# A change to a kernel

A Trainium2 kernel in Tile. Each change is traced through the code before it is run; then its result is given, and at the end why.

## The inputs

From the reference program:

~~~python
kernel_name = 'mk_seq_postln_d1_jaxref_r4_4b3da6'
~~~

The reference program's inputs, by name, type and shape:

~~~text
L0_attn_x: float32 [8, 512, 256]
L0_attn_Wq: float32 [256, 256]
L0_attn_bq: float32 [256]
L0_attn_Wk: float32 [256, 256]
L0_attn_bk: float32 [256]
L0_attn_Wv: float32 [256, 256]
L0_attn_bv: float32 [256]
L0_attn_Wg: float32 [256, 256]
L0_attn_bg: float32 [256]
L0_attn_Wo: float32 [256, 256]
L0_attn_bo: float32 [256]
L0_ffn_gate_w: float32 [16, 256]
L0_ffn_w1: float32 [16, 256, 128]
L0_ffn_w2: float32 [16, 128, 256]
L0_ffn_w3: float32 [16, 256, 128]
L0_ffn_ws1: float32 [256, 256]
L0_ffn_ws2: float32 [256, 256]
L0_ffn_ws3: float32 [256, 256]
~~~

## The kernel

This version passes the check below. Parts that the changes do not touch are left out, as marked.

~~~python
import contextlib
from contextlib import ExitStack
import concourse.bass as bass
import concourse.tile as tile
from concourse import mybir
from concourse.masks import make_identity
from concourse._compat import with_exitstack
FP = mybir.dt.float32
FR = mybir.dt.float32r
BF = mybir.dt.bfloat16
I32 = mybir.dt.int32
U32 = mybir.dt.uint32
AF = mybir.ActivationFunctionType
ALU = mybir.AluOpType
AX = mybir.AxisListType
ET = mybir.EngineType
P = 128
EPS = 1e-5
TOPK = 4
NGROUPS = 4
TOPK_GROUPS = 2
HDIM = 16
ROW = 268
PARTS = ((0, 1, 2, 3, 4, 5), (6, 7))
BANKS = dict(pa=2, pt=2, ph=2, pat=1, py=1)
ACC = ("xraw", "g", "xb", "q", "xe", "xe", "k", "v")
RATES = (0.9, 1.0, 0.5, 0.5, 1.0)
EARLY = 1
KEY = (3, 5)
TAIL = 2
EPACE = (1, 2, 3, 3, 3, 3, 3, 3)
BY_ACT = (4, 4)
WARM = 20
SILU = (True, True)
RCHUNK = 8
class Stream:
    def __init__(self, steps):
        self.steps, self.done = steps, False
    def pull(self, time):
        got = 0.0
        while got < time and not self.done:
            try:
                got += next(self.steps)
            except StopIteration:
                self.done = True
        return got
def weave(main, *others):
    owed = [0.0] * len(others)
    while not main.done:
        took = main.pull(1.0)
        for i, (stream, share) in enumerate(others):
            owed[i] += took * share
            if owed[i] > 0:
                owed[i] -= stream.pull(owed[i])
@with_exitstack
def kernel_body(
    ctx: ExitStack,
    tc: tile.TileContext,
    x: bass.AP,
    Wq: bass.AP,
    bq: bass.AP,
    Wk: bass.AP,
    bk: bass.AP,
    Wv: bass.AP,
    bv: bass.AP,
    Wg: bass.AP,
    bg: bass.AP,
    Wo: bass.AP,
    bo: bass.AP,
    gate_w: bass.AP,
    w1: bass.AP,
    w2: bass.AP,
    w3: bass.AP,
    ws1: bass.AP,
    ws2: bass.AP,
    ws3: bass.AP,
    xT: bass.AP,
    out: bass.AP,
):
    nc = tc.nc
    B, S, D = x.shape
    E, _, I = w1.shape
    SI = ws1.shape[1]
    NT = S // P
    KC = D // P
    SC = SI // P
    GS = E // NGROUPS
    assert S == 512 and D == 256 and I == P and SI == 256
    const = ctx.enter_context(tc.tile_pool(name="const", bufs=1))
    wk = ctx.enter_context(tc.tile_pool(name="wk", bufs=1))
    small = ctx.enter_context(tc.tile_pool(name="small", bufs=2))
    moe = ctx.enter_context(tc.tile_pool(name="moe", bufs=2))
    dram = ctx.enter_context(tc.tile_pool(name="dram", bufs=1, space=bass.MemoryType.DRAM))
    psum = ctx.enter_context(tc.tile_pool(name="psum", bufs=1, space=bass.MemoryType.PSUM))
    def ct(name, shape, dt=FP, tag=None):
        return const.tile(shape, dt, tag=tag or name, name=name)
    ident = ct("ident", [P, P])
# ... lines 98 to 100 left out
    low_f = wk.tile([P, P], FP, tag="rq", name="low_f")
# ... lines 102 to 121 left out
    before = ct("before", [P, NGROUPS, NGROUPS])
# ... lines 123 to 127 left out
    upto = ct("upto", [P, E, E], BF)
    nc.gpsimd.memset(upto, 1.0)
    nc.gpsimd.affine_select(
        out=upto, in_=upto, compare_op=ALU.is_ge, fill=0.0, base=0,
        pattern=[[1, E], [-1, E]], channel_multiplier=0,
    )
    def counted(name, pattern, base, mult, n):
        i = wk.tile([P, n], I32, tag="rq", name=name + "_i")
        nc.gpsimd.iota(i, pattern=pattern, base=base, channel_multiplier=mult)
        f = ct(name, [P, n])
        nc.vector.tensor_copy(f, i)
        return f
    index = counted("index", [[1, E]], 0, 0, E)
    limit_g = ct("limit_g", [P, NGROUPS])
    nc.vector.tensor_scalar(
        limit_g, index[:, 0:NGROUPS], float(TOPK_GROUPS - (NGROUPS - 1)), None, ALU.add
    )
    lane = counted("lane", [[0, 1]], 0, 1, 1)
    second = ct("second", [P, 1])
    nc.vector.tensor_scalar(second, lane, 1.0, None, ALU.min)
    sign = ct("sign", [P, 1])
    nc.vector.tensor_scalar(sign, second, -2.0, 1.0, ALU.mult, ALU.add)
    def split(dst_hi, dst_lo, raw, lo_engine):
        nc.scalar.copy(dst_hi, raw)
        lo_engine.tensor_tensor(dst_lo, raw, dst_hi.bitcast(FP), ALU.subtract)
    def halves(name, parts, width, engine, stage, tag=None):
        raw = wk.tile([P, KC, width], FP, tag=stage, name=f"{name}_raw", bufs=1)
        at = 0
        for src in parts:
            n = src.shape[1]
            nc.sync.dma_start(
                out=raw[:, :, at : at + n], in_=src.rearrange("(c p) n -> p c n", p=P)
            )
            at += n
        hi = ct(name + "_h", [P, KC, width], FR, tag=tag and tag + "_h")
        lo = ct(name + "_l", [P, KC, width], FR, tag=tag and tag + "_l")
        split(hi, lo, raw, engine)
        return hi, lo
    latest = {}
    def behind(ins):
        return tc.issue_after(getattr(ins, "ins", ins)) if ins else contextlib.nullcontext()
    xraws = {}
    xbs = {}
    def load_x(b: int):
        xraws[b] = wk.tile([P, KC, S], FP, tag="xraw", name=f"xraw_{b}")
        latest["x"] = nc.sync.dma_start(out=xraws[b], in_=xT[b].rearrange("(c p) s -> p c s", p=P))
    def load_xb(b: int):
        xbs[b] = wk.tile([P, NT, D], FP, tag="xb", name=f"xb_{b}")
        nc.sync.dma_start(out=xbs[b], in_=x[b].rearrange("(t p) d -> p t d", p=P))
    xsplit = {}
    def split_x(b: int, raw):
        xh = wk.tile([P, KC, S], FR, tag="xh", name=f"xh_{b}")
        xl = wk.tile([P, KC, S], FR, tag="xl", name=f"xl_{b}")
        split(xh, xl, raw, nc.vector)
        xsplit[b] = (xh, xl)
    ones2 = wk.tile([2, P], FP, tag="ek", name="ones2")
    nc.gpsimd.memset(ones2, 1.0)
    pair = ct("pair", [2, P], FR)
    nc.vector.tensor_copy(pair, ones2)
    bias = ct("bias", [2, 2 * D], FR)
    bv_diag = ct("bv_diag", [P, KC, P])
    def load_bias():
        raw = wk.tile([2, 2 * D], FP, tag="rq", name="bias_raw")
# ... lines 191 to 193 left out
        whole = wk.tile([2, 2 * D], FP, tag="q", name="bias_rest")
# ... lines 195 to 206 left out
    warm = psum.tile([P, P], FP, tag="py", name="warm", bufs=BANKS["py"])
    for _ in range(WARM):
        nc.tensor.matmul(warm, ident, ident, start=True, stop=True)
# ... lines 210 to 227 left out
    def load_experts():
        raws = {}
        for e in range(E + 1):
            if e < E:
                raw = moe.tile([P, KC, 2 * I], FP, tag="by", name=f"w13_raw{e}")
                for n, src in enumerate((w1, w3)):
                    with behind(latest["x"]):
                        nc.sync.dma_start(
                            out=raw[:, :, n * I : (n + 1) * I],
                            in_=src[e].rearrange("(c p) i -> p c i", p=P),
                        )
                raw2 = moe.tile([P, D], FP, tag="bx", name=f"w2_raw{e}", bufs=3)
                with behind(latest["x"]):
                    nc.sync.dma_start(out=raw2, in_=w2[e])
                raws[e] = (raw, raw2)
            if e > 0:
                raw, raw2 = raws.pop(e - 1)
                split(w13h[:, e - 1], w13l[:, e - 1], raw, nc.vector)
                split(w2h[:, e - 1], w2l[:, e - 1], raw2, nc.gpsimd)
            yield 1
    gwT = ct("gwT", [P, KC, E])
    def load_gate():
        gw_sb = wk.tile([E, D], FP, tag="rq", name="gw_sb")
        nc.sync.dma_start(out=gw_sb, in_=gate_w)
        pgw = pa("pgw")
        for c in range(KC):
            nc.tensor.transpose(
                pgw[:, c * E : (c + 1) * E], gw_sb[:, c * P : (c + 1) * P], ident[0:E, 0:E]
            )
        nc.vector.tensor_copy(gwT.rearrange("p c e -> p (c e)"), pgw[:, 0 : KC * E])
    x1_d = dram.tile([B, P, NT, D], FP, tag="x1_d", name="x1_d")
    parts = []
    for n, seqs in enumerate(PARTS):
        ntok = len(seqs) * S
        seg = ntok + P
        tiles = (ntok * TOPK + E * (P - 1)) // P
        tiles += tiles % 2
        parts.append(dict(
            n=n, seqs=seqs, ntok=ntok, seg=seg, tiles=tiles, none=ntok * TOPK + tiles * P,
            xs=dram.tile([E * seg + P, ROW], FP, tag=f"xs{n}", name=f"xs{n}"),
            ys=dram.tile([ntok * TOPK + tiles * P, D], FP, tag=f"ys{n}", name=f"ys{n}"),
            scattered=False, returned=False, silu=SILU[n], scale=1.0 if SILU[n] else 0.5,
        ))
    part_of = {b: p for p in parts for b in p["seqs"]}
    for p in parts:
        p["start"] = counted(f"start{p['n']}", [[p["seg"], E]], 0, 0, E)
        p["goal"] = counted(
            f"goal{p['n']}", [[P * TOPK, NT], [1, TOPK]], -p["none"], TOPK, NT * TOPK,
        )
        p["spare"] = counted(
            f"spare{p['n']}", [[P, p["tiles"]]], p["ntok"] * TOPK, 1, p["tiles"]
        )
        p["run"] = p["start"]
    empty = ct("empty", [P, ROW])
    nc.gpsimd.memset(empty, 0.0)
    nc.gpsimd.memset(empty[:, D : D + TOPK], -1.0)
    def apart(ins, part, key):
        ins = getattr(ins, "ins", ins)
        group = f"{key}{part['n']}"
        if part.get(key):
            tc.declare_no_dep(ins, group=group, reason="the rows differ")
        part[key] = True
        tc.add_to_no_dep_group(group, ins)
    def mm3(out_ap, terms, start=True):
        n = len(terms)
        for i, ((lh, ll), (rh, rl)) in enumerate(terms):
            for k, (l, r) in enumerate(((lh, rh), (lh, rl), (ll, rh))):
                nc.tensor.matmul(
                    out_ap, l, r,
                    start=(start and i == 0 and k == 0), stop=(i == n - 1 and k == 2),
                )
    def normal_scale(src, name):
        stats = small.tile([P, NT, 6], FP, tag="stats", name=f"stats{name}")
        mv = small.tile([P, NT, 2], FP, tag="mv", name=f"mv{name}")
        for t in range(NT):
            nc.vector.bn_stats(stats[:, t, :], src[:, t, :])
        for t in range(NT):
            nc.vector.bn_aggr(mv[:, t, :], stats[:, t, :])
        rstd = small.tile([P, NT], FP, tag="rstd", name=f"rstd{name}")
        nc.vector.tensor_scalar(rstd, mv[:, :, 1], EPS, None, ALU.add)
        ins = nc.gpsimd.tensor_tensor(rstd, rstd, mhalf, ALU.pow)
        return mv, rstd, ins
    def normalize(dst, src, mv, rstd, name, by_act):
        if by_act:
            shift = small.tile([P, NT], FP, tag="shift", name=f"shift{name}")
# ... lines 313 to 326 left out
    def pa(name, shape=(P, 512), tag="pa"):
        return psum.tile(list(shape), FP, tag=tag, name=name, bufs=BANKS[tag])
    state = {}
    def keys_values(b: int, t: int):
        st = state[b]
        if t == 0:
            st["k"] = wk.tile([P, NT, D], FP, tag="k", name=f"k_{b}")
            st["v"] = wk.tile([P, NT, KC, P + 1], FP, tag="v", name=f"v_{b}")
            nc.vector.memset(st["v"][:, :, :, P], 1.0)
        xh, xl = xsplit[b]
        pk = pa(f"pk_{b}_{t}")
        cols = slice(t * P, (t + 1) * P)
# ... lines 339 to 346 left out
        ek = wk.tile([P, D], FP, tag="ek", name=f"ek_{b}_{t}")
# ... lines 348 to 352 left out
        nc.vector.scalar_tensor_tensor(k, ek, 1.0, k, ALU.min, ALU.add)
    def by_feature(b: int, m: int, w, name):
        xh, xl = xsplit[b]
        ph = pa(f"{name}_{b}_{m}")
        cols = slice(m * P, (m + 1) * P)
        mm3(ph, [
            ((w[0][:, c, cols], w[1][:, c, cols]), (xh[:, c, :], xl[:, c, :]))
            for c in range(KC)
        ])
        return ph
    def gate(b: int, m: int):
        st = state[b]
        if m == 0:
            st["g"] = wk.tile([P, KC, S], FP, tag="g", name=f"g_{b}")
        pg = by_feature(b, m, wg_, "pg")
        nc.scalar.activation(
            st["g"][:, m, :], pg, AF.Tanh, bias=bg_sb[:, m : m + 1], scale=0.5
        )
    def queries(b: int, m: int):
        st = state[b]
        if m == 0:
            st["q"] = wk.tile([P, KC, S], FP, tag="q", name=f"q_{b}")
        pq = by_feature(b, m, wq_, "pq")
        q = st["q"][:, m, :]
        rq = wk.tile([P, S], FP, tag="rq", name=f"rq_{b}_{m}")
        nc.scalar.activation(q, pq, AF.Exp, bias=bq_sb[:, m : m + 1])
        nc.scalar.activation(rq, pq, AF.Relu, bias=bq_sb[:, m : m + 1])
        nc.vector.scalar_tensor_tensor(q, q, 1.0, rq, ALU.min, ALU.add)
    def keys_by_values(b: int):
        st = state[b]
# ... lines 383 to 390 left out
        total = small.tile([P, KC], FP, tag="ksum", name=f"ksum_{b}")
        nc.vector.tensor_copy(total, pkv[:, :, P])
        st["kv"] = wk.tile([P, KC, P], FP, tag="ek", name=f"kvbd_{b}")
# ... lines 394 to 403 left out
    def attend(b: int, m: int):
        st = state[b]
        if m == 0:
            st["gh"] = wk.tile([P, KC, S], FR, tag="gh", name=f"gh_{b}")
            st["gl"] = wk.tile([P, KC, S], FR, tag="gl", name=f"gl_{b}")
        pat = pa(f"pat_{b}_{m}")
        nc.tensor.matmul(pat, st["kv"][:, m, :], st["q"][:, m, :], start=True, stop=True)
        g = st["g"][:, m, :]
        nc.vector.scalar_tensor_tensor(g, g, 1.0, pat, ALU.add, ALU.mult)
        split(st["gh"][:, m, :], st["gl"][:, m, :], g, nc.vector)
    def project(b: int, t0: int):
        st, xb = state[b], xbs[b]
        gh, gl = st["gh"], st["gl"]
        po = pa(f"po_{b}_{t0}", (P, 2, D))
        for j in range(2):
            cols = slice((t0 + j) * P, (t0 + j + 1) * P)
            nc.tensor.matmul(po[:, j, :], pair, bias[:, D:], start=True, stop=False)
            mm3(po[:, j, :], [
                ((gh[:, m, cols], gl[:, m, cols]), (wo_[0][:, m, :], wo_[1][:, m, :]))
                for m in range(KC)
            ], start=False)
        nc.vector.tensor_tensor(xb[:, t0 : t0 + 2, :], po, xb[:, t0 : t0 + 2, :], ALU.add)
    def scales(b: int):
        state[b]["scales"] = normal_scale(xbs[b], f"1_{b}")
    def standard(b: int):
        st, part, xb = state[b], part_of[b], xbs[b]
        xe = wk.tile([P, NT, ROW], FP, tag="xe", name=f"xe_{b}", bufs=2)
        nc.vector.tensor_scalar(
            xe[:, :, D + TOPK : D + 2 * TOPK], part["goal"].rearrange("p (t k) -> p t k", k=TOPK),
            float(part["seqs"].index(b) * S * TOPK), None, ALU.add,
        )
        normalize(xe, xb, *st["scales"][:2], f"1_{b}", BY_ACT[0])
        st["xe"] = xe
        if b + 1 < B:
            load_xb(b + 1)
    def turn_x1(b: int):
        st, xe = state[b], state[b]["xe"]
        tag = "pt" if b in parts[0]["seqs"] else "pa"
        x1T = wk.tile([P, KC, S], FP, tag="gl" if b + 1 < B else "q", name=f"x1T_{b}")
        for c in range(KC):
            pt = pa(f"pt_{b}_{c}", tag=tag)
            for t in range(NT):
                nc.tensor.transpose(
                    pt[:, t * P : (t + 1) * P], xe[:, t, c * P : (c + 1) * P], ident
                )
            nc.scalar.copy(x1T[:, c, :], pt)
        st["x1T"] = x1T
    def score(b: int):
        st = state[b]
        x1T = st.pop("x1T")
        nc.sync.dma_start(out=x1_d[b], in_=st["xe"][:, :, 0:D])
        pl = pa(f"pl_{b}", (P, NT, E), "pat" if b in parts[0]["seqs"] else "pa")
        for t in range(NT):
            for c in range(KC):
                nc.tensor.matmul(
                    pl[:, t, :], x1T[:, c, t * P : (t + 1) * P], gwT[:, c, :],
                    start=(c == 0), stop=(c == KC - 1),
                )
        top = small.tile([P, NT], FP, tag="top", name=f"top_{b}")
        nc.vector.tensor_reduce(top, pl, AX.X, ALU.max)
        prob = small.tile([P, NT, E], FP, tag="prob", name=f"prob_{b}")
        nc.vector.tensor_tensor(
            prob, pl, top.unsqueeze(2).to_broadcast([P, NT, E]), ALU.subtract
        )
        nc.scalar.activation(prob, prob, AF.Exp)
        st["prob"] = prob
    def groups(b: int):
        st = state[b]
        prob = st["prob"]
        total = small.tile([P, NT], FP, tag="total", name=f"total_{b}")
        nc.vector.tensor_reduce(total, prob, AX.X, ALU.add)
        nc.vector.reciprocal(total, total)
        nc.vector.tensor_tensor(
            prob, prob, total.unsqueeze(2).to_broadcast([P, NT, E]), ALU.mult
        )
        G = NGROUPS
        best = small.tile([P, NT, G], FP, tag="best", name=f"best_{b}")
# ... lines 481 to 483 left out
        ge = small.tile([P, NT, G, G], FP, tag="ge", name=f"ge_{b}", bufs=1)
# ... lines 485 to 491 left out
        ahead = small.tile([P, NT, G], FP, tag="ahead", name=f"ahead_{b}")
        behind = small.tile([P, NT, G], FP, tag="behind", name=f"behind_{b}")
# ... lines 494 to 499 left out
        masked = small.tile([P, NT, E], FP, tag="masked", name=f"masked_{b}", bufs=1)
# ... lines 501 to 506 left out
    def choose(b: int):
        st = state[b]
        masked, xe = st.pop("masked"), st["xe"]
        high = small.tile([P, NT, 8], FP, tag="high", name=f"high_{b}")
        found = small.tile([P, NT, 8], U32, tag="found", name=f"found_{b}")
# ... lines 512 to 516 left out
        pick = small.tile([P, NT, TOPK, E], BF, tag="pick", name=f"pick_{b}", bufs=1)
# ... lines 518 to 521 left out
        sel = small.tile([P, NT, E], BF, tag="sel", name=f"sel_{b}")
        nc.vector.tensor_reduce(sel, pick.rearrange("p t k e -> p t e k"), AX.X, ALU.max)
        st["pick"], st["sel"] = pick, sel
    def rank(b: int):
        st, part = state[b], part_of[b]
        sel, pick, xe, prob = st.pop("sel"), st.pop("pick"), st["xe"], st.pop("prob")
# ... lines 528 to 536 left out
        each = small.tile([P, NT, TOPK, E], FP, tag="each", name=f"each_{b}", bufs=1)
        nc.vector.tensor_tensor(
            each, pick, prob.unsqueeze(2).to_broadcast([P, NT, TOPK, E]), ALU.mult
        )
        place = small.tile([P, NT, E], FP, tag="rankd", name=f"place_{b}", bufs=1)
        nc.vector.tensor_tensor(
            place, pr[:, 0:NT, :], part["run"].unsqueeze(1).to_broadcast([P, NT, E]), ALU.add
        )
        half = small.tile([P, NT, TOPK], FP, tag="half", name=f"half_{b}")
        nc.vector.tensor_reduce(half, each, AX.X, ALU.add)
        run = small.tile([P, E], FP, tag="run", name=f"run_{b}")
        nc.vector.tensor_tensor(run, pr[:, NT, :], part["run"], ALU.add)
        part["run"] = run
        nc.vector.tensor_scalar(
            xe[:, :, D + 2 * TOPK : ROW], half, part["scale"], None, ALU.mult
        )
        nc.vector.tensor_tensor(
            each, pick, place.unsqueeze(2).to_broadcast([P, NT, TOPK, E]), ALU.mult
        )
        slot_f = small.tile([P, NT, TOPK], FP, tag="slot_f", name=f"slot_f_{b}")
        nc.vector.tensor_reduce(slot_f, each, AX.X, ALU.add)
        slot = small.tile([P, NT, TOPK], I32, tag="slot", name=f"slot_{b}")
        nc.vector.tensor_copy(slot, slot_f)
        st["slot"] = slot
    def dispatch(b: int, t: int):
        st, part = state[b], part_of[b]
        for k in range(TOPK):
            with behind(
                state[b + 1]["scales"][2] if b + 1 in state and t > 0 else None
            ):
                ins = nc.gpsimd.indirect_dma_start(
                    out=part["xs"][:, :],
                    out_offset=bass.IndirectOffsetOnAxis(
                        ap=st["slot"][:, t, k : k + 1], axis=0
                    ),
                    in_=st["xe"][:, t, :], in_offset=None,
                )
            apart(ins, part, "scattered")
        if t == NT - 1:
            part["sent"] = b
    def next_x(b: int):
        xsplit.pop(b)
        if b + 1 < B:
            split_x(b + 1, xraws.pop(b + 1))
        if b + 2 < B:
            load_x(b + 2)
    shared_w = {}
    def load_shared():
        for name, parts, tag in (("ws13", (ws1, ws3), "wa"), ("ws2", (ws2,), "wg")):
            hi, lo = (
                ct(f"{name}_{h}", [P, KC, len(parts) * D], FR, tag=f"{tag}_{h}") for h in "hl"
            )
            for i, src in enumerate(parts):
                raw = wk.tile([P, KC, D], FP, tag="rq", name=f"{name}_raw{i}")
                nc.sync.dma_start(out=raw, in_=src.rearrange("(c p) n -> p c n", p=P))
                cols = slice(i * D, (i + 1) * D)
                split(hi[:, :, cols], lo[:, :, cols], raw, nc.vector)
            shared_w[name] = (hi, lo)
    def attention():
        weights_in = load_experts()
        due = 0
        for b in range(B + 2):
            if b < B:
                state[b] = {}
            for step, seq, args, cost in (
                (keys_values, b, (0,), 1300),
                (rank, b - 2, (), 300),
                (keys_values, b, (1,), 1300),
                (dispatch, b - 2, (0,), 0),
                (project, b - 1, (0,), 1300),
                (project, b - 1, (2,), 1300),
                (scales, b - 1, (), 0),
                (dispatch, b - 2, (1,), 0),
                (dispatch, b - 2, (2,), 0),
                (dispatch, b - 2, (3,), 0),
                (keys_values, b, (2,), 1300),
                (keys_values, b, (3,), 1300),
                (gate, b, (0,), 1300),
                (gate, b, (1,), 1300),
                (standard, b - 1, (), 0),
                (turn_x1, b - 1, (), 900),
                (queries, b, (0,), 1300),
                (score, b - 1, (), 1700),
                (queries, b, (1,), 1300),
                (groups, b - 1, (), 0),
                (next_x, b, (), 0),
                (keys_by_values, b, (), 1700),
                (choose, b - 1, (), 0),
                (attend, b, (0,), 850),
                (attend, b, (1,), 850),
            ):
                if 0 <= seq < B:
                    step(seq, *args)
                    if seq == B - 1 and step is gate and args == (1,):
                        load_shared()
                    if seq == B - 1 and step in (next_x, scales):
                        state[step] = True
                if step is gate and seq == 0 and args == (1,):
                    load_gate()
                if cost:
                    yield cost
                    due += cost * EPACE[min(b, B - 1)]
                    while due > 20000:
                        due -= 20000
                        next(weights_in, None)
    def experts(part):
        silu = part["silu"]
        n, seg, J = part["n"], part["seg"], part["tiles"]
        run = part["run"]
        st = part["start"]
        U = J // 2
        run_i = small.tile([P, E], I32, tag="run_i", name=f"run_i{n}", bufs=1)
        nc.vector.tensor_copy(run_i, run)
        cnt = small.tile([P, E], FP, tag="cnt", name=f"cnt{n}", bufs=1)
        nc.vector.tensor_tensor(cnt, run, st, ALU.subtract)
        cnt_i = small.tile([P, E], I32, tag="cnt_i", name=f"cnt_i{n}", bufs=1)
        nc.vector.tensor_scalar(cnt_i, cnt, float(P - 1), None, ALU.add)
        nc.vector.tensor_scalar(cnt_i, cnt_i, 7, None, ALU.logical_shift_right)
        full = small.tile([P, E], FP, tag="full", name=f"full{n}", bufs=1)
        nc.vector.tensor_copy(full, cnt_i)
        pre = small.tile([P, E, E], BF, tag="pick", name=f"pre{n}", bufs=1)
# ... lines 658 to 660 left out
        upto_n = small.tile([P, E], FP, tag="upto_n", name=f"upto_n{n}", bufs=1)
        nc.vector.tensor_reduce(upto_n, pre, AX.X, ALU.add)
        rest = small.tile([P, E], FP, tag="rest", name=f"rest{n}", bufs=1)
        nc.vector.tensor_scalar(rest, full, -1.0, float(seg // P), ALU.mult, ALU.add)
        diag = wk.tile([P, 2, J], FP, tag="rq", name=f"diag{n}")
        for h in range(2):
            at = small.tile([P, 1], FP, tag="at", name=f"lane{n}_{h}", bufs=4)
            nc.vector.tensor_scalar(at, lane, float(h * U), None, ALU.add)
            place = small.tile([P, 2], FP, tag="place", name=f"place{n}_{h}", bufs=2)
            junk = small.tile([P, E], FP, tag="junk", name=f"junk{n}_{h}", bufs=1)
            for i, summed in enumerate((ones_f[:, 0:E], rest)):
                nc.vector.scalar_tensor_tensor(
                    junk, upto_n, at, summed, ALU.is_le, ALU.mult,
                    accum_out=place[:, i : i + 1],
                )
            nc.vector.tensor_scalar(place[:, 0:1], place[:, 0:1], float(E - 1), None, ALU.min)
            nc.vector.tensor_scalar(
                place[:, 1:2], place[:, 1:2], at, float(E * seg // P), ALU.add, ALU.min
            )
            for i in range(2):
                nc.vector.tensor_scalar(
                    diag[:, i, h * U : (h + 1) * U], ident[:, 0:U], place[:, i : i + 1],
                    None, ALU.mult,
                )
        pd = pa(f"pd{n}", (P, 2, J))
        nc.tensor.matmul(pd, ones_f, diag, start=True, stop=True)
        expert = small.tile([P, J], FP, tag="expert", name=f"expert{n}", bufs=1)
        nc.vector.tensor_copy(expert, pd[:, 0, :])
        table = small.tile([P, 2, J], I32, tag="table", name=f"table{n}", bufs=1)
        nc.vector.tensor_copy(table[:, 0, :], pd[:, 0, :])
        nc.vector.tensor_scalar(table[:, 1, :], pd[:, 1, :], float(P), None, ALU.mult)
        yield 100
        def numbers(ap, engine, top, why):
            _, got = nc.values_load_multi_w_load_instructions(
                ap, engines=(engine,), min_val=0, max_val=top,
                skip_runtime_bounds_check_because=why,
            )
            return got
        ins = nc.sync.dma_start(out=part["xs"][E * seg : E * seg + P, :], in_=empty)
# ... lines 700 to 710 left out
        def fetch(u):
# ... lines 712 to 718 left out
            xes[u] = moe.tile([P, 2, ROW], FP, tag="bx", name=f"bx{n}_{u}", bufs=3)
# ... lines 720 to 723 left out
        def turn(u):
            xe = xes[u]
            pt = pa(f"ptb{n}_{u}", (P, 2, KC, P), "pt")
            for i in range(2):
                for c in range(KC):
                    nc.tensor.transpose(pt[:, i, c, :], xe[:, i, c * P : (c + 1) * P], ident)
            xh = moe.tile([P, 2, KC, P], FR, tag="bxh", name=f"bxh{n}_{u}", bufs=2)
            nc.scalar.copy(xh, pt)
            xl = moe.tile([P, 2, KC, P], FR, tag="bxl", name=f"bxl{n}_{u}", bufs=2)
            nc.vector.tensor_tensor(xl, pt, xh.bitcast(FP), ALU.subtract)
            hs[u] = (xh, xl)
        def pick_w(w, e, c=None):
            a = w[:, bass.ds(e, 1)] if c is None else w[:, bass.ds(e, 1), c, :]
            return a.rearrange("p e n -> p (e n)")
        def inner(u):
# ... lines 739 to 749 left out
            hit = small.tile(both, FP, tag="hit", name=f"hit{n}_{u}", bufs=3)
# ... lines 751 to 753 left out
            got = small.tile([P, 2, 2, TOPK], FP, tag="got", name=f"got{n}_{u}", bufs=3)
# ... lines 755 to 758 left out
            at = small.tile([P, 2, 2], FP, tag="at", name=f"at{n}_{u}", bufs=4)
            nc.vector.tensor_reduce(at, got, AX.X, ALU.add)
            to = small.tile([P, 2], I32, tag="to", name=f"to{n}_{u}", bufs=12)
# ... lines 762 to 772 left out
            a = moe.tile([P, 2, I], FP, tag="ba", name=f"ba{n}_{u}", bufs=2)
# ... lines 774 to 783 left out
        def turn_a(u):
            a, to = acts.pop(u)
            pt = pa(f"patb{n}_{u}", (P, 2, P), "pat")
            for i in range(2):
                nc.tensor.transpose(pt[:, i, :], a[:, i, :], ident)
            ah = moe.tile([P, 2, P], FR, tag="bah", name=f"bah{n}_{u}", bufs=2)
            nc.scalar.copy(ah, pt)
            al = moe.tile([P, 2, P], FR, tag="bal", name=f"bal{n}_{u}", bufs=2)
            nc.vector.tensor_tensor(al, pt, ah.bitcast(FP), ALU.subtract)
            aTs[u] = (ah, al, to)
        def outer(u):
            ah, al, to = aTs.pop(u)
            py = pa(f"py{n}_{u}", (P, 2, D), "py")
            for i in range(2):
                e = picks.pop(2 * u + i)
                mm3(py[:, i, :], [
                    ((ah[:, i, :], al[:, i, :]), (pick_w(w2h, e), pick_w(w2l, e)))
                ])
            y = moe.tile([P, 2, D], FP, tag="by", name=f"by{n}_{u}")
            nc.scalar.copy(y, py)
            for i in range(2):
                ins = nc.gpsimd.indirect_dma_start(
                    out=part["ys"][:, :],
                    out_offset=bass.IndirectOffsetOnAxis(ap=to[:, i : i + 1], axis=0),
                    in_=y[:, i, :], in_offset=None,
                )
                apart(ins, part, "returned")
            latest["returned"] = ins
        for u in range(U + 3):
            for v in (range(0, 2) if u == 0 else (u + 1,)):
                if v < U:
                    fetch(v)
            if u < U:
                turn(u)
            if 0 <= u - 1 < U:
                inner(u - 1)
            yield 1300
            if 0 <= u - 2 < U:
                turn_a(u - 2)
            if 0 <= u - 3 < U:
                outer(u - 3)
            yield 1300
    def begin(b: int):
        tag = ACC[b]
        accs[b] = wk.tile(
            [P, NT, D], FP, tag=tag, name=f"acc_{b}", bufs=1 + (tag == "xe")
        )
        nc.sync.dma_start(out=accs[b], in_=x1_d[b])
    def shared(b: int, wide=False):
        ws13, ws2s = shared_w["ws13"], shared_w["ws2"]
        if b not in accs:
            begin(b)
        acc = accs[b]
        xh = wk.tile([P, KC, S], FR, tag="xh", name=f"sh_{b}")
        xl = wk.tile([P, KC, S], FR, tag="xl", name=f"sl_{b}")
        for c in range(KC):
            pt = pa(f"pst_{b}_{c}", tag="pt" if wide else "pa")
            for t in range(NT):
                nc.tensor.transpose(
                    pt[:, t * P : (t + 1) * P], acc[:, t, c * P : (c + 1) * P], ident
                )
            split(xh[:, c, :], xl[:, c, :], pt, nc.vector)
        yield 900
        gh = wk.tile([P, SC, S], FR, tag="gh" if b else "k", name=f"sgh_{b}")
        gl = wk.tile([P, SC, S], FR, tag="gl" if b else "v", name=f"sgl_{b}")
        for m in range(SC):
            hh = []
            for w in range(2):
                h = pa(f"sh{w}_{b}_{m}", tag="ph" if wide else "pa")
                cols = slice(w * SI + m * P, w * SI + (m + 1) * P)
                mm3(h, [
                    ((ws13[0][:, c, cols], ws13[1][:, c, cols]), (xh[:, c, :], xl[:, c, :]))
                    for c in range(KC)
                ])
                hh.append(h)
                yield 1300
            a = wk.tile([P, S], FP, tag="rq", name=f"sa_{b}_{m}")
            nc.scalar.activation(a, hh[0], AF.Silu)
            nc.vector.tensor_tensor(a, hh[1], a, ALU.mult)
            split(gh[:, m, :], gl[:, m, :], a, nc.vector)
        for t0 in range(0, NT, 2):
            pz = pa(f"pz_{b}_{t0}", (P, 2, D))
            for j in range(2):
                cols = slice((t0 + j) * P, (t0 + j + 1) * P)
                mm3(pz[:, j, :], [
                    ((gh[:, m, cols], gl[:, m, cols]), (ws2s[0][:, m, :], ws2s[1][:, m, :]))
                    for m in range(SC)
                ])
            nc.vector.tensor_tensor(
                acc[:, t0 : t0 + 2, :], pz, acc[:, t0 : t0 + 2, :], ALU.add
            )
            yield 1300
    accs = {}
    def collect(b: int, k: int):
        part = part_of[b]
        at = part["seqs"].index(b) * S
        rows = part["ys"][at * TOPK : (at + S) * TOPK, :].rearrange(
            "(t p k) d -> k p t d", p=P, k=TOPK
        )
        with behind(latest.get("returned")):
            nc.gpsimd.dma_start(out=accs[b], in_=rows[k], accum_op=ALU.add)
    def finish(b: int):
        acc = accs.pop(b)
        mv, rstd, _ = normal_scale(acc, f"2_{b}")
        yield 1
        normalize(acc, acc, mv, rstd, f"2_{b}", BY_ACT[1])
        nc.sync.dma_start(out=out[b].rearrange("(t p) d -> p t d", p=P), in_=acc)
        yield 1
    def chain(*steps):
        for g in steps:
            for c in g:
                yield c
    p0, p1 = parts
    mixing = Stream(attention())
    early = Stream(chain(*(shared(b) for b in range(EARLY))))
    first = Stream(experts(p0))
    while p0.get("sent") != p0["seqs"][-1]:
        mixing.pull(1.0)
    while not mixing.done:
        took = mixing.pull(1.0)
        if next_x in state:
            early.pull(took * RATES[0])
            first.pull(took * RATES[1])
    weave(early)
    weave(first)
    ready = set(range(EARLY))
    def shareds(seqs, wide=False):
        for b in seqs:
            for c in shared(b, wide):
                yield c
            ready.add(b)
    def collects(seqs):
        order = sorted(
            ((b, k) for b in seqs for k in range(TOPK)),
            key=lambda c: KEY[0] * c[0] + KEY[1] * c[1],
        )
        for b, k in order:
            while b not in ready:
                yield 1000
            collect(b, k)
            yield 1000
            if k == TOPK - 1:
                for c in finish(b):
                    yield c
    for b in range(B):
        if b not in accs:
            begin(b)
    sums = Stream(shareds(range(EARLY, B - TAIL)))
    done = Stream(collects(p0["seqs"]))
    weave(Stream(experts(p1)), (sums, RATES[2]), (done, RATES[3]))
    weave(sums, (done, 1.0))
    weave(done)
    done = Stream(collects(p1["seqs"]))
    weave(Stream(shareds(range(B - TAIL, B), True)), (done, RATES[4]))
    weave(done)
_INS = [
    'L0_attn_x', 'L0_attn_Wq', 'L0_attn_bq', 'L0_attn_Wk', 'L0_attn_bk', 'L0_attn_Wv',
    'L0_attn_bv', 'L0_attn_Wg', 'L0_attn_bg', 'L0_attn_Wo', 'L0_attn_bo', 'L0_ffn_gate_w',
    'L0_ffn_w1', 'L0_ffn_w2', 'L0_ffn_w3', 'L0_ffn_ws1', 'L0_ffn_ws2', 'L0_ffn_ws3',
]
_OUTS = [((8, 512, 256), 'float32')]
def kernel(**inputs):
# ... lines 946 to 949 left out
    from concourse.bass_utils import run_bass_kernel_spmd as _run
    nc = _bacc.Bacc("TRN2", target_bir_lowering=False, num_devices=1)
    arrays, args = {}, []
    given = {name: _np.ascontiguousarray(inputs[name]) for name in _INS}
    given["xT"] = _np.ascontiguousarray(given["L0_attn_x"].transpose(0, 2, 1))
    for name, a in given.items():
        arrays[f"in_{name}_dram"] = a
        args.append(nc.dram_tensor(f"in_{name}_dram", a.shape, _mybir.dt.from_np(a.dtype), kind="ExternalInput").ap())
    for i, (shape, dtype) in enumerate(_OUTS):
        dt = _mybir.dt.from_np(_np.dtype(dtype))
        args.append(nc.dram_tensor(f"out_{i}_dram", shape, dt, kind="ExternalOutput").ap())
    with _tile.TileContext(nc, schedule_with_timeline_sim=True) as tc:
        kernel_body(tc, *args)
    r = _run(nc, [arrays], core_ids=[0])
# ... lines 964 to 966 left out
~~~

## The check

Each version is built for the chip and then run in the instruction-level simulator with its race detector on. The run must end, and the outputs must be finite and agree with the reference within bounds. A version can fail by a data race, a semaphore race, a deadlock, NaN or inf, wrong values, a read of memory that it has not written, or a refusal by the build. The simulator fills memory that was never written with NaN and refuses most reads of bytes that still belong to an earlier tile. Tile gives a tile its slot at its first write; tiles of one tag take their slots in the order in which the code first writes them, while other ready work may be reordered; a deadlock over slots is found when the kernel is built. The race detector takes semaphore waits and drains, with what follows from them, as order. Queue order serves between TensorE's matmuls and transposes, except in the row-tile case below; on another engine it does not order a compute instruction's write after an earlier compute instruction's read, whatever the distance. It also counts as data races, when nothing orders them, two engines on one PSUM bank and 32-partition quadrant, reads included; two matmuls from different row tiles of one tiling mode into one bank and quadrant; and two Pool instructions in which different Q7 cores both read or both write the same 16 partitions, the cores being counted from each operand's start partition. A wait on an engine's compute instruction covers its earlier compute instructions. Most reads of SBUF or PSUM bytes last written under another tensor's name are refused, padding included.

## Change 1, to the kernel above

~~~diff
--- before.py
+++ after.py
@@ -23,19 +23,20 @@
 ROW = 268
 PARTS = ((0, 1, 2, 3, 4, 5), (6, 7))
 BANKS = dict(pa=2, pt=2, ph=2, pat=1, py=1)
-ACC = ("xraw", "g", "xb", "q", "xe", "xe", "k", "v")
-RATES = (0.9, 1.0, 0.5, 0.5, 1.0)
+ACC = ("g", "xb", "q", "xe", "xe", "k", "v")
+RATES = (0.9, 0.6, 0.35, 0.35, 1.0, 0.3)
 EARLY = 1
 KEY = (3, 5)
-TAIL = 2
+LATE = (7,)
+APART = 4
 EPACE = (1, 2, 3, 3, 3, 3, 3, 3)
 BY_ACT = (4, 4)
-WARM = 20
+WARM = 0
 SILU = (True, True)
 RCHUNK = 8
 class Stream:
     def __init__(self, steps):
-        self.steps, self.done = steps, False
+        self.steps, self.done, self.owed = steps, False, 0.0
     def pull(self, time):
         got = 0.0
         while got < time and not self.done:
@@ -44,14 +45,15 @@
             except StopIteration:
                 self.done = True
         return got
+    def feed(self, time):
+        self.owed += time
+        if self.owed > 0:
+            self.owed -= self.pull(self.owed)
 def weave(main, *others):
-    owed = [0.0] * len(others)
     while not main.done:
         took = main.pull(1.0)
-        for i, (stream, share) in enumerate(others):
-            owed[i] += took * share
-            if owed[i] > 0:
-                owed[i] -= stream.pull(owed[i])
+        for stream, share in others:
+            stream.feed(took * share)
 @with_exitstack
 def kernel_body(
     ctx: ExitStack,
@@ -150,7 +152,7 @@
     def split(dst_hi, dst_lo, raw, lo_engine):
         nc.scalar.copy(dst_hi, raw)
         lo_engine.tensor_tensor(dst_lo, raw, dst_hi.bitcast(FP), ALU.subtract)
-    def halves(name, parts, width, engine, stage, tag=None):
+    def staged(name, parts, width, stage):
         raw = wk.tile([P, KC, width], FP, tag=stage, name=f"{name}_raw", bufs=1)
         at = 0
         for src in parts:
@@ -159,10 +161,15 @@
                 out=raw[:, :, at : at + n], in_=src.rearrange("(c p) n -> p c n", p=P)
             )
             at += n
-        hi = ct(name + "_h", [P, KC, width], FR, tag=tag and tag + "_h")
-        lo = ct(name + "_l", [P, KC, width], FR, tag=tag and tag + "_l")
+        return raw
+    def halved(name, raw, engine, tag=None):
+        shape = list(raw.shape)
+        hi = ct(name + "_h", shape, FR, tag=tag and tag + "_h")
+        lo = ct(name + "_l", shape, FR, tag=tag and tag + "_l")
         split(hi, lo, raw, engine)
         return hi, lo
+    def halves(name, parts, width, engine, stage, tag=None):
+        return halved(name, staged(name, parts, width, stage), engine, tag)
     latest = {}
     def behind(ins):
         return tc.issue_after(getattr(ins, "ins", ins)) if ins else contextlib.nullcontext()
@@ -256,6 +263,7 @@
             )
         nc.vector.tensor_copy(gwT.rearrange("p c e -> p (c e)"), pgw[:, 0 : KC * E])
     x1_d = dram.tile([B, P, NT, D], FP, tag="x1_d", name="x1_d")
+    x1T_d = dram.tile([B, P, KC, S], FP, tag="x1T_d", name="x1T_d")
     parts = []
     for n, seqs in enumerate(PARTS):
         ntok = len(seqs) * S
@@ -447,6 +455,7 @@
                     pt[:, t * P : (t + 1) * P], xe[:, t, c * P : (c + 1) * P], ident
                 )
             nc.scalar.copy(x1T[:, c, :], pt)
+        nc.scalar.dma_start(out=x1T_d[b], in_=x1T)
         st["x1T"] = x1T
     def score(b: int):
         st = state[b]
@@ -559,21 +568,20 @@
         nc.vector.tensor_copy(slot, slot_f)
         st["slot"] = slot
     def dispatch(b: int, t: int):
+        if b not in LATE:
+            for k in range(TOPK):
+                send(b, t, k, state[b + 1]["scales"][2] if b + 1 in state and t > 0 else None)
+    def send(b: int, t: int, k: int, after):
         st, part = state[b], part_of[b]
-        for k in range(TOPK):
-            with behind(
-                state[b + 1]["scales"][2] if b + 1 in state and t > 0 else None
-            ):
-                ins = nc.gpsimd.indirect_dma_start(
-                    out=part["xs"][:, :],
-                    out_offset=bass.IndirectOffsetOnAxis(
-                        ap=st["slot"][:, t, k : k + 1], axis=0
-                    ),
-                    in_=st["xe"][:, t, :], in_offset=None,
-                )
-            apart(ins, part, "scattered")
-        if t == NT - 1:
-            part["sent"] = b
+        with behind(after):
+            ins = nc.gpsimd.indirect_dma_start(
+                out=part["xs"][:, :],
+                out_offset=bass.IndirectOffsetOnAxis(
+                    ap=st["slot"][:, t, k : k + 1], axis=0
+                ),
+                in_=st["xe"][:, t, :], in_offset=None,
+            )
+        apart(ins, part, "scattered")
     def next_x(b: int):
         xsplit.pop(b)
         if b + 1 < B:
@@ -582,16 +590,12 @@
             load_x(b + 2)
     shared_w = {}
     def load_shared():
-        for name, parts, tag in (("ws13", (ws1, ws3), "wa"), ("ws2", (ws2,), "wg")):
-            hi, lo = (
-                ct(f"{name}_{h}", [P, KC, len(parts) * D], FR, tag=f"{tag}_{h}") for h in "hl"
-            )
-            for i, src in enumerate(parts):
-                raw = wk.tile([P, KC, D], FP, tag="rq", name=f"{name}_raw{i}")
-                nc.sync.dma_start(out=raw, in_=src.rearrange("(c p) n -> p c n", p=P))
-                cols = slice(i * D, (i + 1) * D)
-                split(hi[:, :, cols], lo[:, :, cols], raw, nc.vector)
-            shared_w[name] = (hi, lo)
+        shared_w["ws13"] = staged("ws13", (ws1, ws3), 2 * SI, "xraw")
+        shared_w["ws2"] = staged("ws2", (ws2,), D, "rq")
+    def split_shared():
+        for name, tag in (("ws2", "wg"), ("ws13", "wa")):
+            shared_w[name] = halved(name, shared_w[name], nc.vector, tag)
+    sent = set()
     def attention():
         weights_in = load_experts()
         due = 0
@@ -627,9 +631,13 @@
             ):
                 if 0 <= seq < B:
                     step(seq, *args)
+                    if step is dispatch and args == (NT - 1,):
+                        sent.add(seq)
+                    if seq == B - 1 and step is keys_values and args == (0,):
+                        load_shared()
                     if seq == B - 1 and step is gate and args == (1,):
-                        load_shared()
-                    if seq == B - 1 and step in (next_x, scales):
+                        split_shared()
+                    if seq == B - 1 and step in (next_x, scales, attend) and args != (0,):
                         state[step] = True
                 if step is gate and seq == 0 and args == (1,):
                     load_gate()
@@ -662,7 +670,7 @@
         nc.vector.tensor_reduce(upto_n, pre, AX.X, ALU.add)
         rest = small.tile([P, E], FP, tag="rest", name=f"rest{n}", bufs=1)
         nc.vector.tensor_scalar(rest, full, -1.0, float(seg // P), ALU.mult, ALU.add)
-        diag = wk.tile([P, 2, J], FP, tag="rq", name=f"diag{n}")
+        diag = small.tile([P, 2, J], FP, tag="each", name=f"diag{n}", bufs=1)
         for h in range(2):
             at = small.tile([P, 1], FP, tag="at", name=f"lane{n}_{h}", bufs=4)
             nc.vector.tensor_scalar(at, lane, float(h * U), None, ALU.add)
@@ -824,45 +832,58 @@
                 outer(u - 3)
             yield 1300
     def begin(b: int):
-        tag = ACC[b]
+        tag = ACC[b % len(ACC)]
         accs[b] = wk.tile(
             [P, NT, D], FP, tag=tag, name=f"acc_{b}", bufs=1 + (tag == "xe")
         )
         nc.sync.dma_start(out=accs[b], in_=x1_d[b])
-    def shared(b: int, wide=False):
+    accs = {}
+    alone = set()
+    def shared(b: int):
+        wide = "experts" in alone
+        other = wide and b % 2 == 1
         ws13, ws2s = shared_w["ws13"], shared_w["ws2"]
-        if b not in accs:
-            begin(b)
-        acc = accs[b]
-        xh = wk.tile([P, KC, S], FR, tag="xh", name=f"sh_{b}")
-        xl = wk.tile([P, KC, S], FR, tag="xl", name=f"sl_{b}")
-        for c in range(KC):
-            pt = pa(f"pst_{b}_{c}", tag="pt" if wide else "pa")
-            for t in range(NT):
-                nc.tensor.transpose(
-                    pt[:, t * P : (t + 1) * P], acc[:, t, c * P : (c + 1) * P], ident
-                )
-            split(xh[:, c, :], xl[:, c, :], pt, nc.vector)
-        yield 900
+        raw = wk.tile([P, KC, S], FP, tag="xraw", name=f"sraw_{b}")
+        nc.sync.dma_start(out=raw, in_=x1T_d[b])
+        if other:
+            xh, xl = ([
+                moe.tile([P, S], FR, tag=tag, name=f"{tag}_{b}_{c}", bufs=2) for c in range(KC)
+            ] for tag in ("bxh", "bxl"))
+            for c in range(KC):
+                split(xh[c], xl[c], raw[:, c, :], nc.vector)
+        else:
+            h = wk.tile([P, KC, S], FR, tag="xh", name=f"sh_{b}")
+            l = wk.tile([P, KC, S], FR, tag="xl", name=f"sl_{b}")
+            split(h, l, raw, nc.vector)
+            xh, xl = ([half[:, c, :] for c in range(KC)] for half in (h, l))
+        yield 1
         gh = wk.tile([P, SC, S], FR, tag="gh" if b else "k", name=f"sgh_{b}")
         gl = wk.tile([P, SC, S], FR, tag="gl" if b else "v", name=f"sgl_{b}")
         for m in range(SC):
             hh = []
             for w in range(2):
-                h = pa(f"sh{w}_{b}_{m}", tag="ph" if wide else "pa")
+                h = pa(f"sh{w}_{b}_{m}", tag=("pt", "ph")[m] if wide else "pa" if b else "ph")
                 cols = slice(w * SI + m * P, w * SI + (m + 1) * P)
                 mm3(h, [
-                    ((ws13[0][:, c, cols], ws13[1][:, c, cols]), (xh[:, c, :], xl[:, c, :]))
+                    ((ws13[0][:, c, cols], ws13[1][:, c, cols]), (xh[c], xl[c]))
                     for c in range(KC)
                 ])
                 hh.append(h)
                 yield 1300
-            a = wk.tile([P, S], FP, tag="rq", name=f"sa_{b}_{m}")
+            if wide:
+                a = moe.tile([P, S], FP, tag="by", name=f"sa_{b}_{m}")
+            else:
+                a = wk.tile([P, S], FP, tag="rq", name=f"sa_{b}_{m}")
             nc.scalar.activation(a, hh[0], AF.Silu)
             nc.vector.tensor_tensor(a, hh[1], a, ALU.mult)
             split(gh[:, m, :], gl[:, m, :], a, nc.vector)
+        while attend not in state:
+            yield 100
+        if b not in accs:
+            begin(b)
+        acc = accs[b]
         for t0 in range(0, NT, 2):
-            pz = pa(f"pz_{b}_{t0}", (P, 2, D))
+            pz = pa(f"pz_{b}_{t0}", (P, 2, D), "pa" if b else "ph")
             for j in range(2):
                 cols = slice((t0 + j) * P, (t0 + j + 1) * P)
                 mm3(pz[:, j, :], [
@@ -873,7 +894,6 @@
                 acc[:, t0 : t0 + 2, :], pz, acc[:, t0 : t0 + 2, :], ALU.add
             )
             yield 1300
-    accs = {}
     def collect(b: int, k: int):
         part = part_of[b]
         at = part["seqs"].index(b) * S
@@ -894,48 +914,61 @@
             for c in g:
                 yield c
     p0, p1 = parts
-    mixing = Stream(attention())
-    early = Stream(chain(*(shared(b) for b in range(EARLY))))
-    first = Stream(experts(p0))
-    while p0.get("sent") != p0["seqs"][-1]:
-        mixing.pull(1.0)
-    while not mixing.done:
-        took = mixing.pull(1.0)
-        if next_x in state:
-            early.pull(took * RATES[0])
-            first.pull(took * RATES[1])
-    weave(early)
-    weave(first)
-    ready = set(range(EARLY))
-    def shareds(seqs, wide=False):
+    ready, collected = set(), set()
+    def shareds(seqs):
         for b in seqs:
-            for c in shared(b, wide):
+            for c in shared(b):
                 yield c
             ready.add(b)
+            if b in collected:
+                for c in finish(b):
+                    yield c
     def collects(seqs):
         order = sorted(
             ((b, k) for b in seqs for k in range(TOPK)),
             key=lambda c: KEY[0] * c[0] + KEY[1] * c[1],
         )
         for b, k in order:
-            while b not in ready:
-                yield 1000
             collect(b, k)
             yield 1000
             if k == TOPK - 1:
-                for c in finish(b):
-                    yield c
-    for b in range(B):
-        if b not in accs:
-            begin(b)
-    sums = Stream(shareds(range(EARLY, B - TAIL)))
+                collected.add(b)
+                if b in ready:
+                    for c in finish(b):
+                        yield c
+    def late():
+        for b in LATE:
+            while "slot" not in state.get(b, ()):
+                yield 1300
+            for t in range(NT):
+                for k in range(TOPK):
+                    send(b, t, k, latest.get("returned"))
+                    yield 1300 * APART
+    mixing = Stream(attention())
+    early = Stream(shareds(range(EARLY)))
+    first = Stream(experts(p0))
+    late_ = Stream(late())
+    while not mixing.done:
+        took = mixing.pull(1.0)
+        if next_x in state:
+            early.feed(took * RATES[0])
+        if p0["seqs"][-1] in sent and next_x in state:
+            late_.feed(first.pull(took * RATES[1]))
+    weave(first, (late_, 1.0), (early, RATES[5]))
+    weave(early)
+    weave(late_)
+    for b in range(EARLY, B - 1):
+        begin(b)
+    sums = Stream(shareds(range(EARLY, B)))
     done = Stream(collects(p0["seqs"]))
     weave(Stream(experts(p1)), (sums, RATES[2]), (done, RATES[3]))
-    weave(sums, (done, 1.0))
+    alone.add("experts")
     weave(done)
+    if B - 1 not in accs:
+        begin(B - 1)
     done = Stream(collects(p1["seqs"]))
-    weave(Stream(shareds(range(B - TAIL, B), True)), (done, RATES[4]))
-    weave(done)
+    weave(done, (sums, RATES[4]))
+    weave(sums)
 _INS = [
     'L0_attn_x', 'L0_attn_Wq', 'L0_attn_bq', 'L0_attn_Wk', 'L0_attn_bk', 'L0_attn_Wv',
     'L0_attn_bv', 'L0_attn_Wg', 'L0_attn_bg', 'L0_attn_Wo', 'L0_attn_bo', 'L0_ffn_gate_w',
~~~

### Trace

1. The diff, hunk by hunk.
- Constants: `ACC` loses "xraw" (7 entries); new `RATES`, `LATE=(7,)`, `APART`; `WARM=0`.
- `Stream.feed`, `weave`: trace-time pacing only.
- `halves` is cut into `staged` and `halved`; same tags.
- New DRAM tile `x1T_d` [8,128,2,512].
- `turn_x1`: new `nc.scalar.dma_start(out=x1T_d[b], in_=x1T)`.
- `dispatch`/`send`: sequence 7 is not scattered in `attention`.
- `load_shared` stages ws13 in tag "xraw" and ws2 in tag "rq"; `split_shared` writes "wg_h/l", "wa_h/l".
- `attention`: `load_shared` moves to after `keys_values(7,0)`; `split_shared` after `gate(7,1)`; `sent`, `state[attend]`.
- `diag` moves from wk "rq" to small "each", bufs 1.
- `begin`: `ACC[b % 7]`.
- `shared`: reads `x1T_d` into "xraw"; uses "bxh"/"bxl"/"by" and PSUM "pt"/"ph" when wide, "ph" for b=0; acc comes late.
- Driver: new stream `late_`, finish rule by `ready`/`collected`.

2. `WARM = 0`. The tile `warm` (tag "py") is declared and never written. A slot is given at the first write, so it takes none. How the builder treats a tile with no access, the Trainium skill does not say; no verdict rests on it.

3. `x1T_d`. Writer: the DMA from `x1T` (SBUF, float32 to float32, ScalarE queue), after both `nc.scalar.copy(x1T[:, c, :], pt)`. Reader: `dma_start(out=raw, in_=x1T_d[b])`. shared(0) starts at b=7, long after turn_x1(0); shared(7) starts after attention ends. Same name, all 2×512 columns written first.

4. Does the staged ws13 in "xraw" block? The last x load is `load_x(7)` in next_x(5); its readers are `split_x(7)` in next_x(6), traced before `keys_values(7,0)`. Shape [128,2,512] equals the tag's size. Its reader is `split_shared`, and `sraw_0` follows it. "xraw" chain: xraw_7, ws13_raw, sraw_0; each release precedes the next write.

5. The staged ws2 in "rq". Pool `wk` has `bufs=1`, and `staged` passes `bufs=1`. `ws2_raw` is written at b=7 after `keys_values(7,0)`; its readers, `split(hi, lo, raw, engine)`, come only after `gate(7,1)`. Which "rq" tiles are first written in between? Steps in between: rank(5), keys_values(7,1), dispatch(5,·), project(6,·), scales(6), keys_values(7,2), keys_values(7,3), gate(7,0), gate(7,1). The printed lines of keys_values allocate "k", "v", "ek"; `k` is combined as `scalar_tensor_tensor(k, ek, 1.0, k, ...)`, with no second "rq" operand as in `queries`. project, scales and gate print no "rq". Lines of keys_values and rank are left out. The previous occupant is rq_6_1 from queries(6,1), released in iteration 6. The next is rq_7_0 in queries(7,0), after `split_shared`. `diag0` is no longer in "rq". On the printed lines the slot chain has no cycle.

6. The destination "wg_h/l", "wa_h/l". The previous owners are the attention weights; last readers are gate(7,1) and keys_values(7,3), both before `split_shared`. If `wq_` shared "wa", queries(7,·) would still read it; its declaration is left out. The split sits at the same trace point as the old one, and its size 2×512 matches `len(parts) * D`. ws2 is split first: it waits on gate(7,1) matmuls, which need nothing behind it.

7. shared(0) inside attention. `next_x in state` is set at b=7. `h`, `l` take "xh"/"xl", popped by next_x(7); readers queries(7,1) are already traced. `gh`,`gl` take "k","v". k_7 and v_7 are read by keys_by_values(7). Run the feed: the pull that executes groups(6), next_x(7), keys_by_values(7) ends at the yield of 1700, and only then `early.feed(1530)` runs. So keys_by_values(7) is traced before sgh_0 is written. `a` in "rq" follows rq_7_1, already read. PSUM "ph" has 2 slots: sh0_0_0 and sh1_0_0 fill both and are read right after the second yield. `first` interleaves `inner`, whose PSUM lines are left out. If it takes "ph" between the two yields: sh0 holds slot A, inner takes B and releases it within its own call, sh1 takes B. h1 and h3 for I=128, two tiles, fit 512 columns of one bank, but this is unseen.

8. When does `first` start? `sent` gets 5 at dispatch(5,3) in b=7, so it starts with `early`. After pull one: early.feed(1530) traces the split, sh0, sh1 (1+1300+1300), stopping at the yield after sh1, before the Silu. first.pull(1020) traces the preamble and u=0 (fetch, turn). inner(0) comes at u=1, in the pull after attend(7,0): early owed −1071+765 <0, so nothing; first.pull(510) passes the second yield of u=0 only. After attend(7,1): owed −306+765>0, so early reads sh0/sh1 and writes sh0_0_1; then first runs inner(0) with one slot free. Later both slots can be held by sh0_0_1, sh1_0_1 while inner writes "ph". TensorE then waits for the Silu, which depends only on earlier matmuls and on "rq"; the scheduler may reorder ready work, so the Silu runs and frees the slot. No cycle in the printed lines.

9. Accumulator tags. b=0 "g": `while attend not in state` holds `begin(0)` until attend(7,1), the last reader of g_7. b=1 "xb", b=2 "q" (x1T_7), b=3,4 "xe", b=5 "k", b=6 "v", b=7 "g". `begin(1..6)` come after `weave(early)` and `weave(late_)`, so xb_7, x1T_7, xe_6, xe_7, sgh_0, sgl_0 have all readers traced. acc_7 needs finish(0): `ready` holds 0 from `weave(early)`, finish(0) runs at collect(0,3). Could sums reach shared(7) earlier? Seven sequences cost 7800 each; experts(p1) has J=(4096+E·127)//128, and at rate 0.35 feeds far under 46800. Even so collect(0,3), key 15, comes early.

10. acc_5 ("k") and acc_6 ("v") against `gh if b else "k"`: only b=0 uses k/v, so no clash.

11. Collect before shared. `collect` accumulates by DMA into `accs[b]` while `shared` adds into it by VectorE; both are tile accesses that Tile orders, and addition order only moves rounding. finish(b) runs once: whichever of `ready.add` and `collected.add` comes second. `begin` in `shared` and for b=7 is guarded by `b not in accs`, the loop over 1 to 6 comes before `sums` starts, and `accs.pop` needs `ready`, so no second begin.

12. The late scatter of sequence 7. `late` waits for `state[7]["slot"]`, set in rank(7) at b=9. `weave(late_)` ends it before `experts(p1)` is first pulled, so all 16 sends precede every read of xs1. slot_7 and xe_7 stay live through the sends, and no later tile of those tags is first written before them. `behind(latest["returned"])` points to an earlier-traced DMA.

13. `diag` in "each". Part 0: J=(12288+E·127)//128, about 112, 2J floats under 1 KiB, against each = 16·E floats; with E = 16 the tag does not grow. Both halves h=0,1 write all columns.

14. Wide path. "bxh" tile [128,512] float32r = 2 KiB equals [128,2,2,128]; two tiles fill bufs 2, free after experts(p1). "by" holds 2 KiB. "pt" for m=0 and "ph" for m=1, two slots each. `wide` is fixed at the start of each `shared`, after `alone.add`.

15. Weighing. No race, unwritten read or illegal operand was found. The riskiest new access is `ws2_raw` holding the single "rq" slot across keys_values(7,1..3) and gate(7,·); it is closed by `split_shared()` standing before queries(7,0) and by `diag` leaving "rq". The remaining risk is a slot deadlock through lines left out (keys_values, rank, inner) or the unwritten `warm`. The forecast is a pass.

Verdict before the run: it passes the check (chance of passing: 66 in 100).

### Result

The version passed the check.

## Why change 1 passed

A near version deadlocked:

~~~text
DeadlockException: Deadlock detected!
Tile sgh_0_6955 (needed by I-7211, InstTensorCopy from kernel.py::152) is waiting for a slot of tag 'k' of pool 'wk' (bufs=1); all of that tag's slots are held by acc_6_6753.
Tile sa_0_1_7502 (needed by I-7503, InstActivation from kernel.py::864) is waiting for a slot of tag 'rq' of pool 'wk' (bufs=1); all of that tag's slots are held by sa_0_0_7208.
If the tiles on a line above must be live at the same time, raise bufs= for their tag or give some of them another tag.
  line 975, in kernel: with _tile.TileContext(nc, schedule_with_timeline_sim=True) as tc:
~~~

From that version to this one (the hunks that bear on the fault; 11 others are left out):

~~~diff
--- before.py
+++ after.py
@@ -24,18 +24,18 @@
 PARTS = ((0, 1, 2, 3, 4, 5), (6, 7))
 BANKS = dict(pa=2, pt=2, ph=2, pat=1, py=1)
-ACC = ("xraw", "g", "xb", "q", "xe", "xe", "k", "v")
-RATES = (0.9, 1.0, 0.25, 0.45, 1.0, 0.3)
-EARLY = 0
+ACC = ("g", "xb", "q", "xe", "xe", "k", "v")
+RATES = (0.9, 0.6, 0.35, 0.35, 1.0, 0.3)
+EARLY = 1
 KEY = (3, 5)
-LATE = (6, 7)
-APART = 2.0
+LATE = (7,)
+APART = 4
 EPACE = (1, 2, 3, 3, 3, 3, 3, 3)
 BY_ACT = (4, 4)
-WARM = 20
+WARM = 0
 SILU = (True, True)
 RCHUNK = 8
 class Stream:
     def __init__(self, steps):
-        self.steps, self.done = steps, False
+        self.steps, self.done, self.owed = steps, False, 0.0
     def pull(self, time):
         got = 0.0
@@ -828,24 +833,29 @@
             yield 1300
     def begin(b: int):
-        tag = ACC[b]
+        tag = ACC[b % len(ACC)]
         accs[b] = wk.tile(
             [P, NT, D], FP, tag=tag, name=f"acc_{b}", bufs=1 + (tag == "xe")
         )
         nc.sync.dma_start(out=accs[b], in_=x1_d[b])
-    def shared(b: int, wide=False):
+    accs = {}
+    alone = set()
+    def shared(b: int):
+        wide = "experts" in alone
+        other = wide and b % 2 == 1
         ws13, ws2s = shared_w["ws13"], shared_w["ws2"]
-        if b not in accs:
-            begin(b)
-        acc = accs[b]
-        xh = wk.tile([P, KC, S], FR, tag="xh", name=f"sh_{b}")
-        xl = wk.tile([P, KC, S], FR, tag="xl", name=f"sl_{b}")
-        for c in range(KC):
-            pt = pa(f"pst_{b}_{c}", tag="pt" if wide else "pa")
-            for t in range(NT):
-                nc.tensor.transpose(
-                    pt[:, t * P : (t + 1) * P], acc[:, t, c * P : (c + 1) * P], ident
-                )
-            split(xh[:, c, :], xl[:, c, :], pt, nc.vector)
-        yield 900
+        raw = wk.tile([P, KC, S], FP, tag="xraw", name=f"sraw_{b}")
+        nc.sync.dma_start(out=raw, in_=x1T_d[b])
+        if other:
+            xh, xl = ([
+                moe.tile([P, S], FR, tag=tag, name=f"{tag}_{b}_{c}", bufs=2) for c in range(KC)
+            ] for tag in ("bxh", "bxl"))
+            for c in range(KC):
+                split(xh[c], xl[c], raw[:, c, :], nc.vector)
+        else:
+            h = wk.tile([P, KC, S], FR, tag="xh", name=f"sh_{b}")
+            l = wk.tile([P, KC, S], FR, tag="xl", name=f"sl_{b}")
+            split(h, l, raw, nc.vector)
+            xh, xl = ([half[:, c, :] for c in range(KC)] for half in (h, l))
+        yield 1
         gh = wk.tile([P, SC, S], FR, tag="gh" if b else "k", name=f"sgh_{b}")
         gl = wk.tile([P, SC, S], FR, tag="gl" if b else "v", name=f"sgl_{b}")
@@ -934,18 +951,20 @@
     while not mixing.done:
         took = mixing.pull(1.0)
-        if scales in state:
-            early.pull(took * RATES[0])
+        if next_x in state:
+            early.feed(took * RATES[0])
         if p0["seqs"][-1] in sent and next_x in state:
-            late_.pull(first.pull(took * RATES[1]))
+            late_.feed(first.pull(took * RATES[1]))
     weave(first, (late_, 1.0), (early, RATES[5]))
     weave(early)
     weave(late_)
-    for b in range(B):
-        if b not in accs:
-            begin(b)
+    for b in range(EARLY, B - 1):
+        begin(b)
     sums = Stream(shareds(range(EARLY, B)))
     done = Stream(collects(p0["seqs"]))
     weave(Stream(experts(p1)), (sums, RATES[2]), (done, RATES[3]))
+    alone.add("experts")
     weave(done)
+    if B - 1 not in accs:
+        begin(B - 1)
     done = Stream(collects(p1["seqs"]))
     weave(done, (sums, RATES[4]))
~~~

The tightest place is the one-slot tag "k" of pool `wk`. `shared(0)` takes `sgh_0` and `sgl_0` from `tag="gh" if b else "k"` and `"gl" if b else "v"`, and `ACC` puts two accumulators in those tags (here acc_5 and acc_6). The deciding rule comes from the check and the message: a tile takes its slot at its first write, in code order, and keeps it until its last access.

`EARLY = 1` and `weave(early)` trace all of `shared(0)` before `for b in range(EARLY, B - 1): begin(b)`. Every reader of `sgh_0` therefore precedes acc_5's load.

The near version had `EARLY = 0`, so `early` was empty and `for b in range(B)` began all eight accumulators first. Its `ACC[6]` was "k", so acc_6 took the slot and `sgh_0` waited, as the message says. `sa_0_0` is read by the split into `sgh_0`, so it kept "rq" and `sa_0_1` waited. The message does not name the closing edge. Likely acc_6 is freed only after `shared(6)`, whose "rq" tiles queue behind `sa_0_0`.

The kernel before the change has the near version's `ACC` and loop, protected by `EARLY = 1` and `weave(early)`. The deadlock arose while building, so no program was produced. The passing version was not run on a chip.

The trace in hindsight. The forecast was right. Step 9 decided it: `begin(1..6)` follows `weave(early)`, so the readers of sgh_0 and sgl_0 are traced first.

Step 10's conclusion holds, but its reason does not suffice: "only b=0 uses k/v, so no clash". The near version has that same line and deadlocked; trace order closes it. Step 15 named `ws2_raw` as riskiest, which no run shows. Step 15 also wrongly credits `diag` leaving "rq" with closing that risk: `first` starts only once `next_x in state`, after `split_shared()`, so `diag0` is written after `ws2_raw` has been read.

Step 8's figures (1530, −1071, −306) recount correctly. Step 9's 46800 is the cost of six sequences (1 to 6), not of the seven it names. Steps 5 to 8 rested on left-out lines (keys_values, rank, inner, the `wq_` tag). The pass settles, for the build and simulator, the unwritten `warm`, the "rq" chain and the sharing of "ph".

To carry over. When long-lived accumulators borrow one-slot pool tags and a change moves the constants or loops that start them, list each tag's tiles in first-write order. Check that each tile has its last reader traced before the next tile of its tag is first written.
